# Lag of the kept-tile statistics in pass 1, and the naming of the attention score tile

A Trainium2 kernel in raw Bass, reviewed for correctness before it was run.

## The reference

~~~python
import numpy as np
import jax
import jax.numpy as jnp
def _softmax(x, axis=-1):
    return jax.nn.softmax(x, axis=axis)
def _gelu(x):
    return jax.nn.gelu(x, approximate=True)
def _silu(x):
    return jax.nn.silu(x)
def _sigmoid(x):
    return jax.nn.sigmoid(x)
def _layernorm(x, axis=-1, eps=1e-05):
    m = jnp.mean(x, axis=axis, keepdims=True)
    v = jnp.var(x, axis=axis, keepdims=True)
    return (x - m) / jnp.sqrt(v + eps)
def _scatter_add(tgt, idx, src, axis=0):
    return tgt.at[idx].add(src)
def _segment_sum(src, seg, n):
    return jax.ops.segment_sum(src, seg, n)
kernel_name = 'mk_adj_preln_d2_adj_r2_15b897'
def setup_inputs(seed: int=0):
    np.random.seed(seed)
    _w = jnp.asarray
    def _rec_inputs():
        import jax
        import jax.numpy as jnp
        _gk = jax.random.key(seed)
        x = -0.001547 + 1.001 * jax.random.normal(jax.random.fold_in(_gk, 1), (64, 128, 128), jnp.float32)
        _a = jax.random.bernoulli(jax.random.fold_in(_gk, 2), 0.125, (64, 128, 128))
        _a = jnp.logical_or(_a, jnp.swapaxes(_a, -1, -2))
        _a = jnp.logical_or(_a, jnp.eye(128, dtype=bool))
        adj = _a.astype(jnp.int32)
        return (x, adj)
    x, adj = _rec_inputs()
    def _L0_gnn_setup():
        import jax, jax.numpy as jnp
        import numpy as np
        EPS = 1e-05
        NEG = jnp.float32(-9000000000000000.0)
        def _leaky(z):
            return jnp.where(z >= 0, z, 0.01 * z)
        key = jax.random.key(seed)
        ks = jax.random.split(key, 12)
        B, N, d_in, d_hid, d_out = (4, 256, 128, 128, 128)
        d_mid = d_in // 2
        s = lambda fan: 1.0 / np.sqrt(fan)
        inp = {'x': jax.random.normal(ks[0], (B, N, d_in), dtype=jnp.float32), 'A_init': jax.random.randint(ks[1], (B, N, N), 0, 2, dtype=jnp.int32), 'W1': jax.random.normal(ks[2], (d_mid, d_in), dtype=jnp.float32) * s(d_in), 'b1': jnp.zeros((d_mid,), dtype=jnp.float32), 'g1': jnp.ones((d_mid,), dtype=jnp.float32), 'be1': jnp.zeros((d_mid,), dtype=jnp.float32), 'W2': jax.random.normal(ks[3], (1, d_mid), dtype=jnp.float32) * s(d_mid), 'b2': jnp.zeros((1,), dtype=jnp.float32), 'Wg': jax.random.normal(ks[4], (d_hid, d_in), dtype=jnp.float32) * s(d_in), 'bg': jnp.zeros((d_hid,), dtype=jnp.float32), 'gg': jnp.ones((d_hid,), dtype=jnp.float32), 'beg': jnp.zeros((d_hid,), dtype=jnp.float32), 'Wt': jax.random.normal(ks[5], (d_out, d_in + d_hid), dtype=jnp.float32) * s(d_in + d_hid), 'bt': jnp.zeros((d_out,), dtype=jnp.float32)}
        return inp
    _L0_gnn_all = _L0_gnn_setup()
    _L0_gnn_in = {k: v for k, v in _L0_gnn_all.items() if k in ('W1', 'b1', 'g1', 'be1', 'W2', 'b2', 'Wg', 'bg', 'gg', 'beg', 'Wt', 'bt')}
    del _L0_gnn_all
    def _L1_gnn_setup():
        import jax, jax.numpy as jnp
        import numpy as np
        B, N, F_IN, F_OUT = (8, 1024, 128, 128)
        ALPHA = 0.2
        NEG_INF = -9000000000000000.0
        key = jax.random.key(seed)
        k1, k2, k3, k4 = jax.random.split(key, 4)
        mag = 0.1
        inputs = jax.random.normal(k1, (B, N, F_IN), dtype=jnp.float32)
        adj = jax.random.randint(k2, (B, N, N), 0, 2, dtype=jnp.int32)
        W = jax.random.uniform(k3, (F_IN, F_OUT), dtype=jnp.float32, minval=-mag, maxval=mag)
        a = jax.random.uniform(k4, (2 * F_OUT, 1), dtype=jnp.float32, minval=-mag, maxval=mag)
        return {'inputs': inputs, 'adj': adj, 'W': W, 'a': a}
    _L1_gnn_all = _L1_gnn_setup()
    _L1_gnn_in = {k: v for k, v in _L1_gnn_all.items() if k in ('W', 'a')}
    del _L1_gnn_all
    return {'x': x, 'adj': adj, 'L0_gnn_W1': _L0_gnn_in['W1'], 'L0_gnn_b1': _L0_gnn_in['b1'], 'L0_gnn_g1': _L0_gnn_in['g1'], 'L0_gnn_be1': _L0_gnn_in['be1'], 'L0_gnn_W2': _L0_gnn_in['W2'], 'L0_gnn_b2': _L0_gnn_in['b2'], 'L0_gnn_Wg': _L0_gnn_in['Wg'], 'L0_gnn_bg': _L0_gnn_in['bg'], 'L0_gnn_gg': _L0_gnn_in['gg'], 'L0_gnn_beg': _L0_gnn_in['beg'], 'L0_gnn_Wt': _L0_gnn_in['Wt'], 'L0_gnn_bt': _L0_gnn_in['bt'], 'L1_gnn_W': _L1_gnn_in['W'], 'L1_gnn_a': _L1_gnn_in['a']}
def reference(x, adj, L0_gnn_W1, L0_gnn_b1, L0_gnn_g1, L0_gnn_be1, L0_gnn_W2, L0_gnn_b2, L0_gnn_Wg, L0_gnn_bg, L0_gnn_gg, L0_gnn_beg, L0_gnn_Wt, L0_gnn_bt, L1_gnn_W, L1_gnn_a):
    import jax
    import jax.numpy as jnp
    def _L0_gnn_ref(x, A_init, W1, b1, g1, be1, W2, b2, Wg, bg, gg, beg, Wt, bt):
        import jax, jax.numpy as jnp
        import numpy as np
        EPS = 1e-05
        NEG = jnp.float32(-9000000000000000.0)
        def _leaky(z):
            return jnp.where(z >= 0, z, 0.01 * z)
        D = jnp.abs(x[:, :, None, :] - x[:, None, :, :])
        h = jnp.einsum('bijc,oc->bijo', D, W1) + b1
        m = jnp.mean(h, axis=(0, 1, 2))
        v = jnp.mean((h - m) ** 2, axis=(0, 1, 2))
        h = (h - m) / jnp.sqrt(v + EPS) * g1 + be1
        h = _leaky(h)
        s = jnp.einsum('bijo,uo->biju', h, W2)[..., 0] + b2[0]
        s = jnp.where(A_init > 0, s, NEG)
        A = jax.nn.softmax(s, axis=-1)
        y = jnp.einsum('bij,bjc->bic', A, x)
        y = y @ Wg.T + bg
        mg = jnp.mean(y, axis=(0, 1))
        vg = jnp.mean((y - mg) ** 2, axis=(0, 1))
        y = (y - mg) / jnp.sqrt(vg + EPS) * gg + beg
        y = _leaky(y)
        out = jnp.concatenate([x, y], axis=2) @ Wt.T + bt
        return out
    def _L1_gnn_ref(inputs, adj, W, a):
        import jax, jax.numpy as jnp
        import numpy as np
        B, N, F_IN, F_OUT = (8, 1024, 128, 128)
        ALPHA = 0.2
        NEG_INF = -9000000000000000.0
        h = jnp.einsum('bnf,fo->bno', inputs, W)
        attn_self = h @ a[:F_OUT]
        attn_neigh = h @ a[F_OUT:]
        dense = attn_self + jnp.swapaxes(attn_neigh, 1, 2)
        dense = jnp.where(dense >= 0, dense, ALPHA * dense)
        attention = jnp.where(adj > 0, dense, NEG_INF)
        attention = jax.nn.softmax(attention, axis=1)
        h_prime = jnp.einsum('bnm,bmo->bno', attention, h)
        return jax.nn.elu(h_prime)
    h = jnp.maximum(_layernorm(x, axis=-1), 0.0)
    x = x + _L0_gnn_ref(h, adj, L0_gnn_W1, L0_gnn_b1, L0_gnn_g1, L0_gnn_be1, L0_gnn_W2, L0_gnn_b2, L0_gnn_Wg, L0_gnn_bg, L0_gnn_gg, L0_gnn_beg, L0_gnn_Wt, L0_gnn_bt)
    h = jnp.maximum(_layernorm(x, axis=-1), 0.0)
    x = x + _L1_gnn_ref(h, adj, L1_gnn_W, L1_gnn_a)
    return x
_drawn_inputs = setup_inputs
def setup_inputs(seed=0):
    import zlib
    import numpy as np
    out = dict(_drawn_inputs(seed))
    spreads = {'L0_gnn_b1': (0.0, 0.8),
     'L0_gnn_g1': (1.0, 0.2),
     'L0_gnn_be1': (0.0, 0.405),
     'L0_gnn_bg': (0.0, 0.8),
     'L0_gnn_gg': (1.0, 0.2),
     'L0_gnn_beg': (0.0, 0.1),
     'L0_gnn_bt': (0.0, 0.1)}
    factors = {}
    for name, (base, spread) in spreads.items():
        noise = np.random.default_rng([zlib.crc32(name.encode()), seed]).standard_normal(out[name].shape)
        drawn = base * np.exp(spread * noise) if base else spread * noise
        out[name] = jnp.asarray(drawn.astype(out[name].dtype))
    for name, factor in factors.items():
        out[name] = (out[name] * factor).astype(out[name].dtype)
    return out
~~~

## The kernel before

This version passed the check below.

Parts that the change does not touch are left out, as marked.

~~~python
from contextlib import ExitStack
import numpy as np
import concourse.bass as bass
from concourse import mybir
F32 = mybir.dt.float32
I32 = mybir.dt.int32
BF16 = mybir.dt.bfloat16
ALU = mybir.AluOpType
ACT = mybir.ActivationFunctionType
AX = mybir.AxisListType
B, N, C = 64, 128, 128
MID = 64
EPS = 1e-5
NEG = -9e15
SLOPE0, SLOPE1 = 0.01, 0.2
QUAD = 4
NQ = B // QUAD
PAIRS = float(B * N * N)
BLK = 8
NBLK = N // BLK
WIDE = 1024
BANK = 512
DIAG = 5
LAST = 8
CHUNKS = [[k, NBLK - 2 - k] for k in range(7)] + [[7]]
CHUNKS.insert(DIAG, None)
NCH = len(CHUNKS)
TILES = [2] * LAST + [1]
FLAT = sum(TILES) * BANK
PER = 2 * NCH
ROUNDS = 5
ROUND_END = [1, 3, 5, 7, 8]
SLOTS = 6
RECT = 2
LAG1 = 1
LAG = 3
KEEP = (0, 1, 3, 4, 6, 7)
KEPT = [k for k in range(PER) if k % NCH in KEEP]
PLAIN = [k for k in range(PER) if k % NCH not in KEEP]
NK, NP = len(KEPT), len(PLAIN)
PLAIN_SLOTS = NP // 2
ZRING = 4
TAKE = 2
COUNT = 5
LRING = 6
BY_MAX = (0, 1, 4, 6)
MAXED = [k for k in KEPT if k % NCH in BY_MAX]
COUNTED = [k for k in KEPT if k % NCH not in BY_MAX]
ABSED = [k for k in range(PER) if k not in MAXED]
NM, NC, NA = len(MAXED), len(COUNTED), len(ABSED)
PARTS = 3
NR = 2 * ROUNDS
ROUND_ENDS = [e + NCH * c for c in range(2) for e in ROUND_END]
def strip(block):
    return BLK * (block + 1), N - BLK * (block + 1)
def two_layers(nc, x, adj, adj_t, w1, w1_tt, wg_t, wt1_t, wt2_t, l1_w, l1_wt, cols, bt_rows,
               ident_in, fold_in, pair_nodes_in, half_in, out):
    flat = nc.dram_tensor("score_rows", [B, FLAT], F32, kind="Internal").ap()
    kept_dram = nc.dram_tensor("kept_products", [NQ, NK, 128, 2 * BANK], F32, kind="Internal").ap()
    x_n = x.rearrange("b n c -> n b c")
    out_n = out.rearrange("b n c -> n b c")
    adj_n = adj.rearrange("b i j -> i b j")
    adj_tn = adj_t.rearrange("b j i -> j b i")
    with ExitStack() as ctx:
        def sb(name, shape, dt=F32):
            return ctx.enter_context(nc.sbuf_tensor(name, shape, dt))
        def sem(name):
            return ctx.enter_context(nc.semaphore(name))
        w1_sb = sb("w1_sb", [MID, C])
        w1tt_sb = sb("w1tt_sb", [C, 2 * MID])
        wg_sb = sb("wg_sb", [C, C])
        wt1_sb = sb("wt1_sb", [C, C])
        wt2_sb = sb("wt2_sb", [C, C])
        l1w_sb = sb("l1w_sb", [C, C])
        l1wt_sb = sb("l1wt_sb", [C, C])
        col = sb("col", [128, 10])
        G1, BE1, B1, W2, BG, GG, BEG, A1, A2, B2 = (col[:, n:n + 1] for n in range(10))
        bt_sb = sb("bt_sb", [128, C])
        ident = sb("ident", [128, 128])
        fold = sb("fold", [128, 128])
        half = sb("half", [128, NBLK, BLK])
        minus_half = sb("minus_half", [128, 16])
        ones = sb("ones", [128, 128])
        h_nat = sb("h_nat", [N, B, C])
        h_tr = sb("h_tr", [C, B, N])
        diff = [sb(f"diff{s}", [C, 2, WIDE]) for s in range(SLOTS)]
        relu_all = sb("relu_all", [128, SLOTS, WIDE])
        relu = [relu_all[:, s, :] for s in range(SLOTS)]
        kept = [sb(f"kept{s}", [128, 2 * BANK]) for s in range(ZRING)]
        loaded = kept + [diff[SLOTS - 1][:, g, :] for g in range(2)]
        ln = sb("ln", [128, 256])
        sum_d = sb("sum_d", [128, NQ * NP])
        sum_q = sb("sum_q", [128, NQ * NP])
        kept_st = relu[0][:, 0:NQ * NC * 12].rearrange("p (n t s) -> p n t s", t=2, s=6)
        sum_p = relu[1][:, 0:NQ * NM]
        sum_m = relu[1][:, NQ * NM:2 * NQ * NM]
        w1_twice = relu[1][:, 2 * NQ * NM:2 * NQ * NM + MID]
        h_couple = [relu[2][:, 256 * c:256 * c + 256].rearrange("p (g n) -> p g n", g=2) for c in range(2)]
        y_full = relu[2][:, 512:640]
        y_rest = [relu[2][:, 640:768], relu[2][:, 768:896]]
        y_parts = [relu[3][:, 256 * c:256 * c + 64 * PARTS].bitcast(BF16)
                   .rearrange("p (s x) -> p s x", s=PARTS) for c in range(2)]
        pair_nodes = relu_all[:, 4:6, :].rearrange("p s x -> p (s x)").bitcast(BF16)
        st = sb("st", [128, 32])
        w2_rows = sb("w2_rows", [128, 32])
        lin_rows = sb("lin_rows", [C, 2, 32])
        keep_rows = sb("keep_rows", [128, 32])
        w1a = sb("w1a", [C, 128])
        w2a = sb("w2a", [C, 128])
        s_row = [sb(f"s_row{p}", [128, ROUNDS, BANK]) for p in range(2)]
        s_up = sb("s_up", [N, QUAD, N])
        s_dg = sb("s_dg", [N, QUAD, BLK])
        s_all = sb("s_all", [N, QUAD, N])
        s_all2 = sb("s_shift", [N, QUAD, N])
        adj_sb = sb("adj_sb", [N, QUAD, N], I32)
        mneg = sb("mneg", [N, QUAD, N])
        prob = sb("prob", [N, QUAD, N])
        prob_tr = sb("prob_tr", [N, QUAD, N])
        h_q = sb("h_q", [N, QUAD, C])
        mix = sb("mix", [C, QUAD, N])
        rows = sb("rows", [N, 3, QUAD])
        bst = sb("bst", [C, NQ, 6])
        bag = sb("bag", [C, 8])
        psum = ctx.enter_context(nc.psum_tensor("psum", [128, 8, BANK], F32))
        prod = [psum[:, 2 * n:2 * n + 2, :] for n in range(3)]
        score = [psum[:, 6, :], psum[:, 7, :]]
        att = [psum[:, 4, :].rearrange("p (b n) -> p b n", b=QUAD),
               psum[:, 5, :].rearrange("p (b n) -> p b n", b=QUAD)]
        weights_in = sem("weights_in")
        x_in = [sem(f"x_in{g}") for g in range(4)]
        dve_ln = sem("dve_ln")
        centred = sem("centred")
        squared = sem("squared")
        var_ready = sem("var_ready")
        rstd_ready = sem("rstd_ready")
        h_ready = sem("h_ready")
        turned = sem("turned")
        h_tr_ready = sem("h_tr_ready")
        consts_set = sem("consts_set")
        wa_mm = sem("wa_mm")
        wa_ready = sem("wa_ready")
        diff_ready = [sem("diff_ready1"), sem("diff_ready2")]
        abs_ready = [sem("abs_ready1"), sem("abs_ready2")]
        prod_ready = [sem("prod_ready1"), sem("prod_ready2")]
        prod_free = sem("prod_free")
        kept_counted = sem("kept_counted")
        nodes_in = sem("nodes_in")
        nodes_ready = sem("nodes_ready")
        w1_twice_set = sem("w1_twice_set")
        couple_in = [sem("couple_in0"), sem("couple_in1")]
        w1h_mm = sem("w1h_mm")
        max_summed = sem("max_summed")
        w1h_copied = sem("w1h_copied")
        w1h_step = sem("w1h_step")
        w1h_split = sem("w1h_split")
        kept_stored = [sem(f"kept_stored{s}") for s in range(ZRING)]
        kept_in = [sem(f"kept_in{s}") for s in range(LRING)]
        lin_done = sem("lin_done")
        relu_ready = sem("relu_ready")
        shift_mm = sem("shift_mm")
        shift_ready = sem("shift_ready")
        stat = sem("stat")
        stat_sums = sem("stat_sums")
        stat_mm = sem("stat_mm")
        stat_var = sem("stat_var")
        stat_rstd = sem("stat_rstd")
        stat_lin = sem("stat_lin")
        stat_lin_mm = sem("stat_lin_mm")
        pass2_ready = sem("pass2_ready")
        round_done = sem("round_done")
        row_ready = sem("row_ready")
# ... lines 172 to 182 left out
        s_shifted = sem("s_shifted")
        exp_done = sem("exp_done")
        prob_ready = sem("prob_ready")
        prob_turned = sem("prob_turned")
# ... lines 187 to 211 left out
        def sq_tile(g):
            return diff[g][:, :, :].rearrange("p a (b c) -> p (a b) c", c=C)
        def bcast(v, n):
            return v.unsqueeze(2).broadcast_to([v.shape[0], v.shape[1], n])
        def tr_tile(g):
# ... lines 217 to 243 left out
        def _(sp):
# ... lines 245 to 249 left out
            def store_rows(i, c):
                sp.wait_ge(row_ready, (i * 2 + c + 1) * ROUNDS)
                dst = flat[bass.ds(i * QUAD + 2 * c, 2), :]
                for q in range(4):
                    sp.dma_start(dst[:, 0:16 * BANK].rearrange("b (r q x) -> b r q x", q=4, x=BANK)[:, :, q, :],
                                 s_row[c][32 * q:32 * q + 2, 0:4, :]).then_inc(rows_stored[c], 16)
                sp.dma_start(dst[:, 16 * BANK:FLAT], s_row[c][0:2, 4, :]).then_inc(rows_stored[c], 16)
            def load_scores(i, chunks, first):
                if 0 in chunks:
# ... lines 259 to 262 left out
                    else:
                        sp.wait_ge(s_up_clear, 1)
                src = flat[bass.ds(i * QUAD, QUAD), :]
                for k in chunks:
                    at = k * WIDE
# ... lines 268 to 277 left out
            def load_adj(i, first):
                if not first:
                    sp.wait_ge(mask_ready, i)
                sp.dma_start(adj_sb[:, :, :], adj_n[:, bass.ds(i * QUAD, QUAD), :]).then_inc(adj_in, 16)
            def load_h(i, first):
                if not first:
                    sp.wait_ge(mixed, i)
                sp.dma_start(h_q[:, :, :], h_nat[:, bass.ds(i * QUAD, QUAD), :]).then_inc(hq_in, 16)
            def load_couple(i, c):
                if not isinstance(i, int) or i > 0:
                    sp.wait_ge(w1h_mm, 2 * i + c - 1)
                sp.dma_start(h_couple[c], h_tr[:, bass.ds(i * QUAD + 2 * c, 2), :]).then_inc(couple_in[c], 16)
            def store_kept(i, last):
                for n in range(NK):
# ... lines 292 to 338 left out
        def _(pool):
# ... lines 340 to 353 left out
            def split(i, c):
# ... lines 355 to 358 left out
                for n in range(PARTS):
                    nc.gpsimd.tensor_tensor(y_parts[c][:, n, :], full[n], ones[:, :], ALU.mult)\
                      .then_inc(w1h_step if n < PARTS - 1 else w1h_split, 1)
                    if n < PARTS - 1:
                        pool.wait_ge(w1h_step, (2 * i + c) * 4 + 2 * n + 1)
                        nc.gpsimd.tensor_tensor(full[n + 1], full[n], y_parts[c][:, n, :], ALU.subtract)\
                          .then_inc(w1h_step, 1)
                        pool.wait_ge(w1h_step, (2 * i + c) * 4 + 2 * n + 2)
# ... lines 367 to 373 left out
            def assemble(i):
# ... lines 375 to 377 left out
                nc.gpsimd.tensor_tensor(s_all[:, :, :].rearrange("p b (k j) -> p b k j", j=BLK),
                                        s_dg[:, :, :].unsqueeze(2).broadcast_to([N, QUAD, NBLK, BLK]),
                                        half[:, :, :].unsqueeze(1).broadcast_to([N, QUAD, NBLK, BLK]),
                                        ALU.mult).then_inc(diag_set, 1)
                pool.wait_ge(adj_in, (i + 1) * 16)
# ... lines 383 to 385 left out
                nc.gpsimd.tensor_tensor(s_all[:, :, :], s_all[:, :, :], s_up[:, :, :], ALU.add)\
                  .then_inc(s_half_ready, 1)
                nc.gpsimd.tensor_scalar(mneg[:, :, :], adj_sb[:, :, :], 0.0, NEG, ALU.is_le, ALU.mult)\
                  .then_inc(mask_ready, 1)
            pool.wait_ge(weights_in, 16 * 12)
# ... lines 391 to 397 left out
        def _(act):
# ... lines 399 to 426 left out
                                         accum_out=sum_q[:, bass.ds(i * NP + PLAIN.index(k), 1)]).then_inc(prod_free, 1)
                    return
                n = KEPT.index(k)
                if depth > 0 or n >= ZRING:
                    back, m = (0, n - ZRING) if n >= ZRING else (1, n - ZRING + NK)
                    if KEPT[m] in COUNTED:
                        act.wait_ge(kept_counted, (i - back) * NC + COUNTED.index(KEPT[m]) + 1)
                    act.wait_ge(kept_stored[n % ZRING], (i * (NK // ZRING) + n // ZRING) * 16)
                if k in COUNTED:
                    nc.scalar.copy(kept[n % ZRING][:, :], tile.rearrange("p a b -> p (a b)")).then_inc(prod_free, 1)
                    return
                m = MAXED.index(k)
                nc.scalar.activation(kept[n % ZRING][:, :], tile.rearrange("p a b -> p (a b)"), ACT.Identity,
                                     accum_out=sum_p[:, bass.ds(i * NM + m, 1)]).then_inc(max_summed, 1)
                if shift_wait:
                    act.wait_ge(shift_ready, 1)
                nc.scalar.activation(tile, tile, ACT.Square, bias=sc(0),
                                     accum_out=sum_m[:, bass.ds(i * NM + m, 1)]).then_inc(prod_free, 1)
            def copy_w1h(i, c):
                act.wait_ge(w1h_mm, 2 * i + c + 1)
                if not isinstance(i, int) or i > 0 or c > 0:
                    act.wait_ge(w1h_split, 2 * i + c)
                nc.scalar.copy(y_full, score[1][:, 0:128]).then_inc(w1h_copied, 1)
            def pass1_body(i, first, last=False):
                for k in range(PER):
                    absolute(0, i, k)
                    if k >= TAKE:
                        take(i, k - TAKE, 0 if first else 1, first and k == TAKE)
                    elif not first:
                        take(i - 1, k - TAKE + PER, 1)
                    if k == 5:
                        copy_w1h(i, 1)
                    if k == 13 and not last:
                        copy_w1h(i + 1, 0)
            copy_w1h(0, 0)
            pass1_body(0, True)
            with act.Fori(1, NQ - 1) as i:
                pass1_body(i, False)
            pass1_body(NQ - 1, False, True)
            for k in range(PER - TAKE, PER):
                take(NQ - 1, k, 1)
            def rectify(i, k, depth):
                t = TILES[k % NCH]
                if depth > 0 or k >= SLOTS:
                    act.wait_ge(round_done, rounds_before(i, k - SLOTS))
                if k in PLAIN:
                    p = PLAIN.index(k)
                    act.wait_ge(prod_ready[1], i * NP + p + 1)
                    src = prod[p % 2][:, 0:t, :].rearrange("p a b -> p (a b)")
                else:
                    n = KEPT.index(k)
                    act.wait_ge(kept_in[n % LRING], (i * (NK // LRING) + n // LRING + 1) * 16)
                    src = loaded[n % LRING][:, :]
                nc.scalar.activation(relu[k % SLOTS][:, 0:t * BANK], src, ACT.Relu, bias=sc(14), scale=sc(12))\
                  .then_inc(relu_ready, 1)
            def exps(i):
                act.wait_ge(s_shifted, i + 1)
                nc.scalar.activation(prob[:, :, :], s_all2[:, :, :], ACT.Exp).then_inc(exp_done, 1)
            def pass2_body(i, depth):
                for k in range(PER):
                    if k in PLAIN:
                        absolute(1, i, k)
                    if k >= RECT:
                        rectify(i, k - RECT, depth)
                    elif depth > 0:
                        rectify(i - 1, k - RECT + PER, depth - 1)
                    for step, j in att_steps({25: exps}, i, k, depth):
                        step(j)
            act.wait_ge(pass2_ready, 1)
            pass2_body(0, 0)
            pass2_body(1, 1)
            with act.Fori(2, NQ) as i:
                pass2_body(i, 2)
            for k in range(PER - RECT, PER):
                rectify(NQ - 1, k, 2)
            exps(NQ - 2)
            exps(NQ - 1)
            act.wait_ge(bn2_ready, 1)
            final["scalar"](act, bag, h_nat, h_tr)
        @block.tensor
        def _(pe):
            pe.wait_ge(weights_in, 16 * 12)
            nc.tensor.matmul(psum[:, 0, 0:1], l1wt_sb[:, :], A1, start=True, stop=True)
            nc.tensor.matmul(psum[:, 0, 1:2], l1wt_sb[:, :], A2, start=True, stop=True).then_inc(wa_mm, 1)
            pe.wait_ge(wa_ready, 1)
            for g in range(4):
                pe.wait_ge(h_ready, g + 1)
                if g >= 2:
                    pe.wait_ge(h_tr_ready, g - 1)
                for b in range(16):
                    last = nc.tensor.transpose(tr_tile(g)[:, b // 4, 128 * (b % 4):128 * (b % 4) + 128],
                                               h_nat[:, 16 * g + b, :], ident[:, :])
                last.then_inc(turned, 1)
            pe.wait_ge(h_tr_ready, 4)
            def products(phase, i, k):
                at, slot = diff_place(phase, i, k)
                n = k % 3 if phase == 0 else PLAIN.index(k) % 2
                pe.wait_ge(abs_ready[phase], i * NA + ABSED.index(k) + 1 if phase == 0 else at + 1)
                for t in range(TILES[k % NCH]):
                    for g in range(2):
                        last = nc.tensor.matmul(prod[n][MID * g:MID * g + MID, t, :], w1tt_sb[:, 0:MID],
                                                diff[slot][:, g, t * BANK:t * BANK + BANK],
                                                start=True, stop=True)
                last.then_inc(prod_ready[phase], 1)
            def products_by_max(i, k):
                at, slot = diff_place(0, i, k)
                c = k // NCH
                m = BY_MAX.index(k % NCH)
                pe.wait_ge(w1h_split, 2 * i + c + 1)
                pe.wait_ge(diff_ready[0], at + 1)
                for t in range(2):
                    for g in range(2):
                        nc.tensor.matmul(prod[k % 3][MID * g:MID * g + MID, t, :], w1_twice,
                                         diff[slot][:, g, t * BANK:t * BANK + BANK], start=True, stop=False)
                    for n in range(PARTS):
# ... lines 542 to 615 left out
            def att_sum(i):
                pe.wait_ge(s_half_ready, i + 1)
                for b in range(QUAD):
                    nc.tensor.matmul(att[0][:, b, :], ident[:, :], s_all[:, b, :], start=True, stop=False)
                    last = nc.tensor.matmul(att[0][:, b, :], s_all[:, b, :], ident[:, :], start=False, stop=True)
                last.then_inc(s_sum, 1)
            def att_turn(i):
                pe.wait_ge(prob_ready, i + 1)
                for b in range(QUAD):
                    last = nc.tensor.transpose(att[1][:, b, :], prob[:, b, :], ident[:, :])
                last.then_inc(prob_turned, 1)
            def att_mix(i):
                pe.wait_ge(prob_tr_ready, i + 1)
                pe.wait_ge(hq_in, (i + 1) * 16)
                for b in range(QUAD):
                    last = nc.tensor.matmul(att[0][:, b, :], h_q[:, b, :], prob_tr[:, b, :], start=True, stop=True)
                last.then_inc(mixed, 1)
            def att_out(i):
# ... lines 634 to 636 left out
            ATT = {22: att_sum, 27: att_turn, 29: att_mix, 31: att_out}
# ... lines 638 to 665 left out
        def _(dve):
# ... lines 667 to 671 left out
            def centre(g):
                dve.wait_ge(x_in[g], 16)
                dve.wait_ge(dve_ln, ln_step(nc.vector.tensor_reduce(ln_sum(g), group(g), AX.X, ALU.add)))
                dve.wait_ge(dve_ln, ln_step(nc.vector.tensor_scalar(ln_sum(g), ln_sum(g), 1.0 / C, None, ALU.mult)))
                nc.vector.tensor_tensor(group(g), group(g), bcast(ln_sum(g), C), ALU.subtract).then_inc(centred, 1)
            def scale(g):
                dve.wait_ge(squared, g + 1)
                dve.wait_ge(dve_ln, ln_step(nc.vector.tensor_reduce(ln_sq(g), sq_tile(g), AX.X, ALU.add)))
                nc.vector.tensor_scalar(ln_var(g), ln_sq(g), 1.0 / C, EPS, ALU.mult, ALU.add).then_inc(var_ready, 1)
                dve.wait_ge(rstd_ready, g + 1)
                nc.vector.scalar_tensor_tensor(group(g), group(g), 0.0, bcast(ln_rstd(g), C), ALU.max, ALU.mult)\
                  .then_inc(h_ready, 1)
            dve.wait_ge(wa_mm, 1)
# ... lines 685 to 694 left out
            def differences(phase, i, k, depth):
# ... lines 696 to 701 left out
                tile = diff[slot]
                two = h_tr[:, bass.ds(i * QUAD + 2 * c, 2), :]
                op = ALU.max if phase == 0 and k in MAXED else ALU.subtract
                if CHUNKS[m] is None:
                    for g in range(2):
                        one = h_tr[:, bass.ds(i * QUAD + 2 * c + g, 1), :].rearrange("p a (k j) -> p (a k) j", j=BLK)
                        last = nc.vector.tensor_tensor(
                            tile[:, g, :].rearrange("p (k i j) -> p k i j", i=BLK, j=BLK),
                            one.unsqueeze(2).broadcast_to([C, NBLK, BLK, BLK]),
                            one.unsqueeze(3).broadcast_to([C, NBLK, BLK, BLK]), ALU.subtract)
                    last.then_inc(diff_ready[phase], 1)
                    return
# ... lines 714 to 729 left out
            def pass1_body(i, first):
                for k in range(PER):
                    differences(0, i, k, 0 if first else 1)
                    if k - COUNT in COUNTED:
                        count_kept(i, k - COUNT)
                    elif k - COUNT + PER in COUNTED and not first:
                        count_kept(i - 1, k - COUNT + PER)
                    if first and k == TAKE + 1:
                        dve.wait_ge(shift_mm, 1)
# ... lines 739 to 742 left out
            with dve.Fori(1, NQ) as i:
                pass1_body(i, False)
            for k in range(PER - COUNT, PER):
                if k in COUNTED:
                    count_kept(NQ - 1, k)
# ... lines 748 to 753 left out
            dve.wait_ge(kept_counted, NQ * NC)
            v_d = sum_d[:, :].rearrange("p (q k) -> p q k", k=NP // 2)[:, :, PLAIN.index(DIAG)]
            v_q = sum_q[:, :].rearrange("p (q k) -> p q k", k=NP // 2)[:, :, PLAIN.index(DIAG)]
            nc.vector.tensor_reduce(sc(1), sum_d[:, :], AX.X, ALU.add)
            nc.vector.tensor_reduce(sc(2), v_d, AX.X, ALU.add)
            nc.vector.tensor_reduce(sc(24), sum_p, AX.X, ALU.add)
            nc.vector.tensor_reduce(sc(25), sum_m, AX.X, ALU.add)
            nc.vector.tensor_reduce(sc(4), sum_q[:, :], AX.X, ALU.add)
            then(nc.vector.tensor_reduce(sc(5), v_q, AX.X, ALU.add))
            nc.vector.scalar_tensor_tensor(sc(3), sc(1), 2.0, sc(2), ALU.mult, ALU.subtract)
            then(nc.vector.scalar_tensor_tensor(sc(6), sc(4), 2.0, sc(5), ALU.mult, ALU.subtract))
            kept_n = float(2 * NQ * NC * 2 * BANK)
            then(nc.vector.scalar_tensor_tensor(sc(6), sc(25), 2.0, sc(6), ALU.mult, ALU.add))
            then(nc.vector.bn_aggr(st[:, 20:22], kept_st[:, :, :, :].rearrange("p n t s -> p (n t s)")))
            then(nc.vector.tensor_scalar(sc(22), sc(20), kept_n, None, ALU.mult))
            nc.vector.scalar_tensor_tensor(sc(22), sc(24), 2.0, sc(22), ALU.mult, ALU.add)
            then(nc.vector.tensor_tensor(sc(23), sc(20), sc(0), ALU.add))
            then(nc.vector.tensor_tensor(sc(23), sc(23), sc(23), ALU.mult))
            then(nc.vector.tensor_tensor(sc(23), sc(23), sc(21), ALU.add))
            nc.vector.scalar_tensor_tensor(sc(6), sc(23), kept_n, sc(6), ALU.mult, ALU.add).then_inc(stat_sums, 1)
            dve.wait_ge(stat_mm, 1)
            then(nc.vector.tensor_scalar(sc(7), score[0][:, 1:2], 1.0 / PAIRS, None, ALU.mult))
            then(nc.vector.tensor_tensor(sc(8), sc(7), sc(0), ALU.add))
            then(nc.vector.tensor_tensor(sc(9), sc(8), sc(8), ALU.mult))
            then(nc.vector.scalar_tensor_tensor(sc(9), score[0][:, 2:3], 1.0 / PAIRS, sc(9), ALU.mult, ALU.subtract))
            nc.vector.tensor_scalar(sc(10), sc(9), EPS, None, ALU.add).then_inc(stat_var, 1)
            dve.wait_ge(stat_rstd, 1)
            then(nc.vector.tensor_tensor(sc(12), sc(11), G1, ALU.mult))
            then(nc.vector.tensor_tensor(sc(13), sc(7), B1, ALU.add))
            then(nc.vector.tensor_tensor(sc(13), B1, sc(13), ALU.subtract))
            then(nc.vector.tensor_tensor(sc(14), sc(13), sc(12), ALU.mult))
            then(nc.vector.tensor_tensor(sc(14), sc(14), BE1, ALU.add))
            then(nc.vector.tensor_scalar(sc(15), W2, SLOPE0, None, ALU.mult))
            then(nc.vector.tensor_tensor(sc(16), sc(15), sc(12), ALU.mult))
            nc.vector.tensor_tensor(sc(17), sc(15), sc(14), ALU.mult).then_inc(stat_lin, 1)
            for g in range(2):
                part = slice(MID * g, MID * g + MID)
                nc.vector.tensor_scalar(w2_rows[part, g:g + 1], col[part, 3:4], 1.0 - SLOPE0, None, ALU.mult)
                nc.vector.tensor_copy(keep_rows[part, g:g + 1], st[part, 16:17])
            dve.wait_ge(stat_lin_mm, 1)
            for g in range(2):
                nc.vector.tensor_copy(lin_rows[:, g, g:g + 1], score[0][:, 3:4])
            nc.vector.tensor_tensor(sc(18), score[0][:, 4:5], B2, ALU.add).then_inc(pass2_ready, 1)
            dve.wait_ge(pass2_ready, 1)
            def evacuate(i, done, depth):
                c, r = divmod(done, ROUNDS)
                dve.wait_ge(round_done, i * NR + done + 1)
                if depth > 0:
                    dve.wait_ge(rows_stored[c], i * 80)
                p = 128 if r < ROUNDS - 1 else 32
                nc.vector.tensor_copy(s_row[c][0:p, r, :], score[done % 2][0:p, :]).then_inc(row_ready, 1)
            def link(i, n, ins):
                ins.then_inc(dve_att, 1)
                dve.wait_ge(dve_att, i * 4 + n)
            def att_scores(i):
                dve.wait_ge(s_sum, i + 1)
                dve.wait_ge(mask_ready, i + 1)
                nc.vector.scalar_tensor_tensor(s_all2[:, :, :], att[0], sc(18), mneg[:, :, :], ALU.add, ALU.add)\
                  .then_inc(s_masked, 1)
                dve.wait_ge(s_masked, i + 1)
                link(i, 1, nc.vector.tensor_reduce(rows[:, 0, :], s_all2[:, :, :], AX.X, ALU.max))
                nc.vector.tensor_tensor(s_all2[:, :, :], s_all2[:, :, :], bcast(rows[:, 0, :], N), ALU.subtract)\
                  .then_inc(s_shifted, 1)
            def att_norm(i):
                dve.wait_ge(exp_done, i + 1)
                link(i, 2, nc.vector.tensor_reduce(rows[:, 1, :], prob[:, :, :], AX.X, ALU.add))
                link(i, 3, nc.vector.reciprocal(rows[:, 2, :], rows[:, 1, :]))
                nc.vector.tensor_tensor(prob[:, :, :], prob[:, :, :], bcast(rows[:, 2, :], N), ALU.mult)\
                  .then_inc(prob_ready, 1)
            def att_copy(i):
                dve.wait_ge(prob_turned, i + 1)
                nc.vector.tensor_copy(prob_tr[:, :, :], att[1]).then_inc(prob_tr_ready, 1)
            def att_mix(i):
                dve.wait_ge(mixed, i + 1)
                nc.vector.tensor_copy(mix[:, :, :], att[0]).then_inc(mix_ready, 1)
            def att_y(i):
                dve.wait_ge(y_mm, i + 1)
                y = h_nat[:, bass.ds(i * QUAD, QUAD), :]
                link(i, 4, nc.vector.tensor_scalar(y, att[1], BG, None, ALU.add))
                nc.vector.bn_stats(bst[:, bass.ds(i, 1), :].rearrange("p a s -> p (a s)"),
                                   y.rearrange("p b n -> p (b n)")).then_inc(y_ready, 1)
            ATT = {26: att_scores, 29: att_norm, 31: att_copy, 33: att_mix, 35: att_y}
            AHEAD = 3
            def pass2_body(i, depth):
                for k in range(PER):
                    if k in PLAIN:
                        differences(1, i, k, depth)
                    for j, done in ended(i, k, LAG + AHEAD, depth):
                        evacuate(j, done, depth if k >= LAG + AHEAD else depth - 1)
                    for step, j in att_steps(ATT, i, k, depth):
                        step(j)
            pass2_body(0, 0)
            pass2_body(1, 1)
            with dve.Fori(2, NQ) as i:
                pass2_body(i, 2)
            for k in range(LAG + AHEAD):
                for j, done in ended(NQ, k, LAG + AHEAD, 2):
                    evacuate(j, done, 2)
            for step, j in att_rest(ATT):
                step(j)
            def then2(n, ins):
                ins.then_inc(bn2, 1)
                dve.wait_ge(bn2, n)
            dve.wait_ge(y_ready, NQ)
            then2(1, nc.vector.bn_aggr(bag[:, 0:2], bst[:, :, :].rearrange("p q s -> p (q s)")))
            nc.vector.tensor_scalar(bag[:, 2:3], bag[:, 1:2], EPS, None, ALU.add).then_inc(bn2_var, 1)
            dve.wait_ge(bn2_rstd, 1)
            then2(2, nc.vector.tensor_tensor(bag[:, 4:5], bag[:, 3:4], GG, ALU.mult))
            then2(3, nc.vector.tensor_tensor(bag[:, 5:6], bag[:, 0:1], bag[:, 4:5], ALU.mult))
            nc.vector.tensor_tensor(bag[:, 6:7], BEG, bag[:, 5:6], ALU.subtract).then_inc(bn2_ready, 1)
            final["vector"](dve, h_nat, bn2_ready)
def final_tiles(nc, sb, sem, diff, relu, psum):
    NS = 4
    NI = B // (4 * NS)
    store = [t[:, n // 2, BANK * (n % 2):BANK * (n % 2) + BANK] for t in diff for n in range(4)] + \
            [t[:, BANK * n:BANK * n + BANK] for t in relu for n in range(2)]
    store = [t.rearrange("p (b n) -> p b n", b=4) for t in store]
    X, H, Y, CEN, SQ, X1, HT = (store[NS * n:NS * n + NS] for n in range(7))
    H2T, MASK, DEN, HWN, MIN, OUT = (store[NS * n:NS * n + NS] for n in range(6))
# ... lines 873 to 948 left out
    def scalar(act, bag, h_nat, h_tr):
# ... lines 950 to 966 left out
        def body_b(i, first):
# ... lines 968 to 972 left out
            for q in range(NS):
                act.wait_ge(shifted, at(i, q))
                nc.scalar.activation(DEN[q], DEN[q], ACT.Exp).then_inc(expd, 1)
            for q in range(NS):
                act.wait_ge(att_mm, at(i, q))
# ... lines 978 to 980 left out
            for q in range(NS):
                act.wait_ge(neg_ready, at(i, q))
                nc.scalar.activation(MIN[q], MIN[q], ACT.Exp, scale=-1.0).then_inc(neg_exp, 1)
        loop(act, body_a)
        for q in range(NS):
# ... lines 986 to 1028 left out
    def vector(dve, h_nat, bn2_ready):
        LINKS_A, LINKS_B = 3, 5
        def body_a(i, first):
            steps = iter(range(1, LINKS_A * NS + 1))
            def link(ins):
                ins.then_inc(dve_a, 1)
                dve.wait_ge(dve_a, i * LINKS_A * NS + next(steps))
            for q in range(NS):
                dve.wait_ge(y_act, at(i, q))
                nc.vector.scalar_tensor_tensor(Y[q], Y[q], SLOPE0, Y[q], ALU.mult, ALU.max).then_inc(y_leaky, 1)
            for q in range(NS):
                sm = small[:, q]
# ... lines 1041 to 1046 left out
                dve.wait_ge(x1_ready, at(i, q))
                link(nc.vector.tensor_reduce(sm[:, 0, :], x1, AX.X, ALU.add))
                link(nc.vector.tensor_scalar(sm[:, 0, :], sm[:, 0, :], 1.0 / C, None, ALU.mult))
                nc.vector.tensor_tensor(CEN[q], x1, bc(sm[:, 0, :]), ALU.subtract).then_inc(cen_ready, 1)
            for q in range(NS):
                sm = small[:, q]
                dve.wait_ge(sq_ready, at(i, q))
                link(nc.vector.tensor_reduce(sm[:, 1, :], SQ[q], AX.X, ALU.add))
                nc.vector.tensor_scalar(sm[:, 2, :], sm[:, 1, :], 1.0 / C, EPS, ALU.mult, ALU.add).then_inc(var2_ready, 1)
            for q in range(NS):
                dve.wait_ge(rstd2_ready, at(i, q))
                nc.vector.scalar_tensor_tensor(CEN[q], CEN[q], 0.0, bc(small[:, q, 3, :]), ALU.max, ALU.mult)\
                  .then_inc(h2_ready, 1)
        def body_b(i, first):
            steps = iter(range(1, LINKS_B * NS + 1))
            def link(ins):
                ins.then_inc(dve_b, 1)
                dve.wait_ge(dve_b, i * LINKS_B * NS + next(steps))
# ... lines 1065 to 1067 left out
            for q in range(NS):
                sm = small[:, q]
                dve.wait_ge(den_low, at(i, q))
                link(nc.vector.tensor_tensor(DEN[q], bank[q][0], DEN[q], ALU.max))
                dve.wait_ge(mask_set, at(i, q))
                link(nc.vector.tensor_tensor(DEN[q], DEN[q], MASK[q], ALU.add))
                link(nc.vector.tensor_reduce(sm[:, 0, :], DEN[q], AX.X, ALU.max))
                nc.vector.tensor_tensor(DEN[q], DEN[q], bc(sm[:, 0, :]), ALU.subtract).then_inc(shifted, 1)
            for q in range(NS):
                sm = small[:, q]
                dve.wait_ge(expd, at(i, q))
                link(nc.vector.tensor_reduce(sm[:, 1, :], DEN[q], AX.X, ALU.add))
                link(nc.vector.reciprocal(sm[:, 2, :], sm[:, 1, :]))
                dve.wait_ge(hw_mm, at(i, q))
                nc.vector.tensor_tensor(HWN[q], bank[q][1], bc(sm[:, 2, :]), ALU.mult).then_inc(hwn_ready, 1)
            for q in range(NS):
                dve.wait_ge(neg_exp, at(i, q))
                if not first:
                    dve.wait_ge(out_stored[q], i * 16)
                nc.vector.scalar_tensor_tensor(OUT[q], bank[q][1], 0.0, MIN[q], ALU.max, ALU.add).then_inc(elu_ready, 1)
            for q in range(NS):
                dve.wait_ge(elu_ready, at(i, q))
# ... lines 1090 to 1110 left out
def kernel(**inputs):
# ... lines 1112 to 1135 left out
    aps = [nc.dram_tensor(k, v.shape, mybir.dt.from_np(v.dtype), kind="ExternalInput").ap() for k, v in arrays.items()]
    out = nc.dram_tensor("out", (B, N, C), F32, kind="ExternalOutput").ap()
# ... lines 1138 to 1141 left out
~~~

## The change

In pass 1 the Vector engine takes batch-norm statistics of the COUNTED kept product tiles a fixed number of steps after it builds their differences. The change shortens that lag from five steps to four, so statistics are taken sooner and ring slots of `kept` are released earlier to the Scalar engine. It also renames the Python handle of the SBUF tensor "s_shift" from `s_all2` to `s_shift`, so that handle and tensor agree.

~~~diff
--- before.py
+++ after.py
@@ -40,9 +40,9 @@
 NK, NP = len(KEPT), len(PLAIN)
 PLAIN_SLOTS = NP // 2
 ZRING = 4
 TAKE = 2
-COUNT = 5
+COUNT = 4
 LRING = 6
 BY_MAX = (0, 1, 4, 6)
 MAXED = [k for k in KEPT if k % NCH in BY_MAX]
 COUNTED = [k for k in KEPT if k % NCH not in BY_MAX]
@@ -110,9 +110,9 @@
         s_row = [sb(f"s_row{p}", [128, ROUNDS, BANK]) for p in range(2)]
         s_up = sb("s_up", [N, QUAD, N])
         s_dg = sb("s_dg", [N, QUAD, BLK])
         s_all = sb("s_all", [N, QUAD, N])
-        s_all2 = sb("s_shift", [N, QUAD, N])
+        s_shift = sb("s_shift", [N, QUAD, N])
         adj_sb = sb("adj_sb", [N, QUAD, N], I32)
         mneg = sb("mneg", [N, QUAD, N])
         prob = sb("prob", [N, QUAD, N])
         prob_tr = sb("prob_tr", [N, QUAD, N])
@@ -480,9 +480,9 @@
                 nc.scalar.activation(relu[k % SLOTS][:, 0:t * BANK], src, ACT.Relu, bias=sc(14), scale=sc(12))\
                   .then_inc(relu_ready, 1)
             def exps(i):
                 act.wait_ge(s_shifted, i + 1)
-                nc.scalar.activation(prob[:, :, :], s_all2[:, :, :], ACT.Exp).then_inc(exp_done, 1)
+                nc.scalar.activation(prob[:, :, :], s_shift[:, :, :], ACT.Exp).then_inc(exp_done, 1)
             def pass2_body(i, depth):
                 for k in range(PER):
                     if k in PLAIN:
                         absolute(1, i, k)
@@ -807,13 +807,13 @@
                 dve.wait_ge(dve_att, i * 4 + n)
             def att_scores(i):
                 dve.wait_ge(s_sum, i + 1)
                 dve.wait_ge(mask_ready, i + 1)
-                nc.vector.scalar_tensor_tensor(s_all2[:, :, :], att[0], sc(18), mneg[:, :, :], ALU.add, ALU.add)\
+                nc.vector.scalar_tensor_tensor(s_shift[:, :, :], att[0], sc(18), mneg[:, :, :], ALU.add, ALU.add)\
                   .then_inc(s_masked, 1)
                 dve.wait_ge(s_masked, i + 1)
-                link(i, 1, nc.vector.tensor_reduce(rows[:, 0, :], s_all2[:, :, :], AX.X, ALU.max))
-                nc.vector.tensor_tensor(s_all2[:, :, :], s_all2[:, :, :], bcast(rows[:, 0, :], N), ALU.subtract)\
+                link(i, 1, nc.vector.tensor_reduce(rows[:, 0, :], s_shift[:, :, :], AX.X, ALU.max))
+                nc.vector.tensor_tensor(s_shift[:, :, :], s_shift[:, :, :], bcast(rows[:, 0, :], N), ALU.subtract)\
                   .then_inc(s_shifted, 1)
             def att_norm(i):
                 dve.wait_ge(exp_done, i + 1)
                 link(i, 2, nc.vector.tensor_reduce(rows[:, 1, :], prob[:, :, :], AX.X, ALU.add))
~~~

## The check

The check is the build for the chip, then a run in the instruction-level simulator with its race detector on. The run must end, and the outputs must be finite and agree with the reference within bounds. The ways it can end:

A. it passes
B. a data race: two accesses to the same memory (SBUF, PSUM or DRAM) that nothing orders, a PSUM bank conflict among them
C. a semaphore race: a wait that different increments can meet, or an increment or clear that is not ordered with a wait and can change what the wait sees
D. deadlock or hang: instructions wait on each other for ever, whether the build finds the cycle, the simulator stops, or the run times out
E. NaN or inf turns up in an output or on the way
F. wrong values: finite, but they differ from the reference by more than the check allows
G. a read of memory that was never written or still holds another tile's data, or an access out of bounds
H. the build refuses the kernel: no space, an operand or instruction that the hardware rules do not allow, or a check of the builder such as low-precision accumulation
I. the chip stops the program with an error

## The review, before the run

**What really changes.** Sizes, layouts and instructions stay the same. `COUNT` moves the DVE's `count_kept(i, k)` from after differences k+5 to after differences k+4. The rename touches one definition and its uses in `exps` and `att_scores`.

**Coverage of the counts.** NCH is 9 and PER is 18. KEPT is 0,1,3,4,6,7,9,10,12,13,15,16. COUNTED is 3,7,12,16, so NC is 4.
- With COUNT = 4, tiles 3, 7 and 12 are counted at steps 7, 11 and 16 of the same trip.
- Tile 16 falls at step 2 of the next trip, because 2 - 4 + 18 = 16 satisfies `elif k - COUNT + PER in COUNTED and not first`.
- The tail `range(PER - COUNT, PER)` is 14..17 and picks up the last trip's 16.
- Each tile is counted once, in the old order. The total of 64 meets `dve.wait_ge(kept_counted, NQ * NC)`.

**Deadlock, the main risk.** The DVE now blocks on take(k) before it issues differences k+5.
- ACT runs take(k) in its step k+2, after `absolute(0, i, k+2)`, so ACT needs differences only up to k+2.
- PE has three product buffers (`prod[k % 3]`). Product k+3 needs the buffer that take(k) frees, so nothing PE must issue before product k goes past k+2.
- Every needed difference therefore precedes the blocked point, with two steps to spare.

`copy_w1h(i, 1)` sits at the end of ACT step 5, after take(3), so count(3) does not depend on it. Tile 7 is taken at ACT step 9, behind that copy. Tile 12 is taken at ACT step 14, behind `copy_w1h(i + 1, 0)` of step 13. Both copies wait for PE and Pool work that already had to finish within ACT's own position. At the two counts the DVE has already issued differences 11 and 16.

For tile 16, ACT step 0 of the next trip does `take(i - 1, 16)`, while the DVE has passed differences 2. On the first trip take(0) waits for `shift_ready`. The DVE deals with `shift_mm` at step TAKE + 1 = 3, ahead of its first count at step 7.

**Reverse waits.** ACT waits on `kept_counted` before it reuses a slot:
- n=6 (tile 9, ACT step 11) waits for tile 3;
- n=9 (tile 13, step 15) waits for tile 7;
- n=0 (tile 0, step 2 of the next trip) waits for tile 12;
- n=3 (tile 4, step 6 of the next trip) waits for tile 16.

The matching counts now come at DVE steps 7, 11, 16 and next-trip 2, so all come earlier. The wait values do not contain COUNT.

**Races on `kept`.** ACT writes a slot, then the DVE and the store DMA read it. Reuse is held by `act.wait_ge(kept_counted, ...)` and `act.wait_ge(kept_stored[n % ZRING], ...)`. The body of `count_kept` is not shown and deserves the least trust. It must hold an explicit wait that covers ACT's copy, such as one for the copy's `prod_free` increment. The old lag could not have ordered it implicitly: reusing one of six difference slots at step k+5 concerns tile k-1, and product completion is not completion of ACT's copy. The passing version therefore had to contain a tile-based wait, which stays valid at the shorter lag.

**Semaphores.** Every `take` branch increments `prod_free` once, on ACT, in order. `kept_counted` comes from the DVE in unchanged order.

**Statistics storage.** `kept_st` needs 16·4·12 = 768 of the 1024 columns of `relu[0]`. Its first write moves one step earlier within pass 1, and no shown pass-1 user shares it. Pass 2 starts after the aggregation.

**Rename.** The tensor was already named "s_shift", so space and address are unchanged. The semaphore is `s_shifted`, a different name. The masked-score chain keeps `s_masked` and `link(i, 1, ...)`. That matters because the Trainium skill's VectorE page says a same-engine read-after-write needs a semaphore. A leftover `s_all2` in an omitted line would stop the build, but the visible roles (Pool assembles `s_all`, PE sums it, DVE shifts, ACT exponentiates) leave no other user.

**Numerics.** The same values land at the same statistics positions, so the result should not change.

Chances: A 93%, B 1.5%, C 1%, D 2%, E 0.2%, F 0.5%, G 0.3%, H 1.3%, I 0.2%.

Forecast: A

## The result

The version passed the check.

## Which parts matter

Each of these was run through the same check:

- the change without its part at lines 44 to 44 (from `COUNT = 5`) of the kernel before: passed the check

## Why

The change has one part that alters the program and one that does not. `COUNT = 4` moves the Vector engine's `count_kept(i, k)` from after the differences of step k+5 to after those of step k+4. The rename keeps `sb("s_shift", [N, QUAD, N])`, so the tensor, its size and its accesses stay the same.

**Each tile is counted once, in order.** COUNTED is 3, 7, 12, 16. With a lag of 4 the counts fall at steps 7, 11 and 16 of the same trip, and tile 16 falls at step 2 of the next trip. The tail `for k in range(PER - COUNT, PER):` covers steps 14 to 17, so it takes the last trip's tile 16. All three places use `COUNT` by name, so the total stays 16·4 = 64 for `dve.wait_ge(kept_counted, NQ * NC)`. A literal left in the tail, starting above 16, would lose a count and leave that wait unmet (not run).

**Forward wait, DVE on ACT.** In code order, the DVE issues differences k+4 and then counts tile k. The Scalar engine runs `absolute(0, i, k)` before `take(i, k - TAKE, ...)`, so take(k) stands behind absolute k+2. That needs differences no later than k+2, which are two steps ahead of the count. A lag of 1 would cross this line for tile 3: count(3) would stand before differences 5, while take(3) stands behind absolute 5, and tile 5 is in ABSED. The two engines would then wait on each other, provided the left-out body of `absolute` waits for that difference (not run).

**The copies between takes.** `copy_w1h(i, 1)` ends ACT step 5, when takes up to 3 have run, so with three product buffers PE can have reached product 6 at most. The copy after step 13 stands behind takes up to 11, so product 14 at most. The counts of tiles 7 and 12 come after differences 11 and 16, so neither copy can need a difference that the DVE is holding back.

**Reverse wait, ACT on DVE.** `act.wait_ge(kept_counted, (i - back) * NC + COUNTED.index(KEPT[m]) + 1)` guards slot reuse:
- Tile 9 waits for tile 3.
- Tile 13 waits for tile 7.
- The next trip's tile 0 waits for tile 12.
- The next trip's tile 4 waits for tile 16.

These values do not contain `COUNT`, and every matching count now comes one step earlier.

**Copy before count.** The count reads what `nc.scalar.copy(kept[n % ZRING][:, :], ...)` writes. If the six difference slots are used in turn, their reuse at that step concerns tiles before k and gives no such order, so `count_kept` needs a wait tied to the tile, most likely on `prod_free`. Its body is left out. The race detector accepted both lags, which fits such a wait. With the wait only on products, the DVE could read the slot while ACT writes it (not run).

**What the runs decide.** The change without the `COUNT` part, which is the rename with a lag of 5, passed. The full change passed too. So the rename passes the check without the shorter lag, and both lags pass it with the rename. The runs do not show the lower limit of the lag, and they do not say whether the shorter lag saves time.

## On a chip

The pass says nothing about speed on a chip: the DVE now reaches its wait for a copy one step sooner, and no run shown measures whether that stalls the differences behind it. The orderings rest on semaphores in the code, and for those in left-out lines, such as the wait that `count_kept` needs, the evidence here is the simulator run with its race detector.

## The review in hindsight

The forecast of A was right. The deciding step was to put both engines in code order: "ACT needs differences only up to k+2", set against a DVE that blocks only after differences k+4. The four slot-reuse pairs, worked out as tiles 9, 13, 0 and 4 with their counts, closed the reverse direction.

One step was thinner than the rest: "Both copies wait for PE and Pool work that already had to finish within ACT's own position." For the PE work this is too strong: the matmul that each copy waits for on `w1h_mm` need not have finished at that point, it only has to need no difference that the DVE is holding back, and that was asserted rather than counted. The number that closes it is in the printed code: `prod[k % 3]`, with PE's wait for a free buffer in the left-out lines, lets PE run at most three products past the last take, so product 6 at the first copy and 14 at the second, before differences 11 and 16.

The review rightly named `count_kept` as the place deserving least trust. Its conclusion that a tile-based wait stands there was an inference from the version that passed before, and the pass agrees with it without showing the line.

## What to carry to other kernels

When a lag between two engines shrinks, write both instruction streams in code order and find the last thing the producer needs from the consumer; the new lag must stay behind that point, here two steps of slack with `COUNT = 4` against `TAKE = 2`. Then redo the wrap into the next trip and the tail after the loop, and check that they use the same constant. For a reused slot, confirm that the guarding wait counts tiles and does not depend on the lag. For a rename of a handle, check that the underlying tensor and every use stay the same and that the new name is not already bound to something else.
